# A change to a kernel

A Trainium2 kernel in raw Bass. Each change is traced through the code before it is run; then its result is given, and at the end why.

## The inputs

The reference program's inputs, by name, type and shape:

~~~text
x: float32 [625, 1024]
src: int32 [10625]
dst: int32 [10625]
edge_type_8: int32 [10625]
edge_weight: float32 [10625]
L0_gnn_W: float32 [1024, 1024]
L0_mix_Wq: float32 [1024, 1024]
L0_mix_Wk: float32 [1024, 1024]
L0_mix_Wv: float32 [1024, 1024]
L0_mix_proj: float32 [1024, 256]
L0_ffn_router_w: float32 [1024, 16]
L0_ffn_router_b: float32 [16]
L0_ffn_w_gate: float32 [16, 1024, 1408]
L0_ffn_w_up: float32 [16, 1024, 1408]
L0_ffn_w_down: float32 [16, 1408, 1024]
L0_ffn_sw_gate: float32 [1024, 1408]
L0_ffn_sw_up: float32 [1024, 1408]
L0_ffn_sw_down: float32 [1408, 1024]
L1_gnn_weight: float32 [8, 1024, 1024]
L1_gnn_root: float32 [1024, 1024]
L1_gnn_bias: float32 [1024]
L1_gnn_w_gate: float32 [2048, 1024]
L1_gnn_b_gate: float32 [1024]
L1_mix_Wqkv: float32 [1024, 3072]
L1_mix_bqkv: float32 [3072]
L1_mix_Wout: float32 [1024, 1024]
L1_mix_bout: float32 [1024]
L1_mix_omega: float32 [64, 256]
L1_ffn_w_router: float32 [1024, 8]
L1_ffn_w1: float32 [8, 1024, 64]
L1_ffn_w3: float32 [8, 1024, 64]
L1_ffn_w2: float32 [8, 64, 1024]
L1_ffn_ws1: float32 [1024, 64]
L1_ffn_ws3: float32 [1024, 64]
L1_ffn_ws2: float32 [64, 1024]
~~~

## The kernel

This version passes the check below. Parts that the changes do not touch are left out, as marked.

~~~python
import concourse.bass as bass
from concourse import mybir
ALU = mybir.AluOpType
ACT = mybir.ActivationFunctionType
F32 = mybir.dt.float32
F32R = mybir.dt.float32r
BF16 = mybir.dt.bfloat16
I32 = mybir.dt.int32
U32 = mybir.dt.uint32
U16 = mybir.dt.uint16
I16 = mybir.dt.int16
AX = mybir.AxisListType.X
N, D, T, TP = 625, 1024, 5, 125
NT, H = 628, 314
KD = D // 128
EC = 85
NCH, NBK = 123, 40
NG, GC = 32, 3
NW = NG * GC
# ... lines 20 to 28 left out
        self.name, self.sem, self.step, self.n, self.at = name, nc.alloc_semaphore(name), step, 0, {}
    def up(self, *keys):
        self.n += self.step
        for k in keys:
            self.at[k] = self.n
        return self.sem, self.step
# ... lines 35 to 42 left out
class Line:
    def __init__(self, e, counting):
        self.e, self.counting, self.had = e, counting, {}
    def wait_ge(self, sig, *key):
        v = sig.n if not key else sig.at.get(key[0], 0) if self.counting else sig.at[key[0]]
        if v > self.had.get(sig.name, 0):
            self.e.wait_ge(sig.sem, v)
            self.had[sig.name] = v
class Banks:
# ... lines 52 to 58 left out
    def count(self):
        n = [0] * 8
        for key, got in self.group.items():
            for i, b in enumerate(got):
# ... lines 63 to 65 left out
                self.emptied[b].at["all", key, i] = n[b]
    def take(self, key, n=1, wide=1):
        got, at = [], self.next
# ... lines 69 to 79 left out
        for i, b in enumerate(got):
            for j in range(wide):
                self.last[b + j] = (self.emptied[b], ("all", key, i))
        self.group[key] = got
        return got
    def before(self, key, i=None):
        return self.need[key][i] if i is not None else [x for y in self.need[key] for x in y]
    def out(self, key, i=0, tag=None):
        self.outs.setdefault((key, i), []).append(tag)
        return self.emptied[self.group[key][i]].sem, 1
    def done(self, key, i=0, tag=None):
        return self.emptied[self.group[key][i]], (key, i, tag)
    def empty(self, key, i=0):
        return self.emptied[self.group[key][i]], ("all", key, i)
# ... lines 94 to 101 left out
class Chunk:
    def __init__(self, key, src, n, region, keep=None, pool=False, raw=None):
        self.key, self.src, self.n, self.region, self.keep, self.pool, self.raw = key, src, n, region, keep, pool, raw
class Weights:
    def __init__(self, m):
        self.m, self.all, self.of = m, [], {}
    def add(self, key, src, n, region, **how):
        self.of[key] = len(self.all)
        self.all.append(Chunk(key, src, n, region, **how))
    def place(self, raws, rings):
        for r in range(3):
            mine = [c for c in self.all if c.region == r]
            was, held, slot, i = {}, {}, 0, 0
            for c in mine:
# ... lines 116 to 118 left out
                c.raw_over, was[c.raw] = was.get(c.raw), c
                c.at = self.m[c.raw][:, 0:c.n]
                if c.keep:
                    c.hi, c.lo, c.over, c.slot = *c.keep, None, None
# ... lines 123 to 125 left out
                c.over, held[c.slot] = held.get(c.slot), c
                c.hi, c.lo = self.m[c.slot + "_h"][:, 0:c.n], self.m[c.slot + "_l"][:, 0:c.n]
        self.rings = rings
    def due(self, key, done):
        i = self.of[key]
        r = self.all[i].region
        end = min(i + len(self.rings[r]), len(self.all))
        while self.all[end - 1].region != r:
            end -= 1
        return self.all[done:end]
class Memory:
# ... lines 137 to 139 left out
    def at(self, name, off, n, dt=F32):
        assert off % 32 == 0 and off + n * (2 if dt in (BF16, U16, I16) else 4) <= self.size, (name, off, n)
        return self.nc.alloc_sbuf_tensor_at(name, [128, n], dt, offset=self.base + off)[:, :]
# ... lines 143 to 152 left out
def ts(e, out, x, s1, s2, op0, op1=None):
    return e.tensor_scalar(out, x, s1, s2, op0) if op1 is None else e.tensor_scalar(out, x, s1, s2, op0, op1)
def stt(e, out, x, s, y, op0, op1):
    return e.scalar_tensor_tensor(out=out, in0=x, scalar=s, in1=y, op0=op0, op1=op1)
# ... lines 157 to 164 left out
class Program:
    def __init__(self, nc, a, out):
# ... lines 167 to 171 left out
        self.d_edges = nc.dram_tensor("scr_edges", (128 * NCH, 4), F32).ap()
# ... lines 173 to 184 left out
        self.ident, self.iota = m["cst"][:, 0:128], m["cst"][:, 128:128 + NT]
# ... lines 186 to 189 left out
    def memory(self, nc):
# ... lines 191 to 200 left out
        def at(name, off, n, dt=F32):
            m[name] = M.at(name, off, n, dt)
        def pair(name, off, n):
            at(name + "_h", off, n, F32R)
            at(name + "_l", off + (n * 4 + 31) // 32 * 32, n, F32R)
# ... lines 206 to 312 left out
        small("cst", 128 + NT)
# ... lines 314 to 331 left out
        at("none", B, NCH * 4)
        at("se", B, NW * 4)
        pair("sw", B + 1984, NW)
        at("off", B + 2752, NG, I32)
# ... lines 336 to 359 left out
        for n in ("lg", "pr", "o1", "o2", "q1"):
# ... lines 361 to 377 left out
    def landed(self, name):
        name = "landed_" + name
        if name not in self.sigs:
            self.sigs[name] = Sig(self.nc, name, 16)
        return self.sigs[name]
    def weights(self):
# ... lines 384 to 387 left out
        for i in range(2):
            W.add(("proj", i), a["proj"][i], 1024, 0, keep=kept("proj", i, 1024), pool=i == 1)
        for n in ("Wk", "Wq"):
            for o in range(KD):
                if n == "Wk":
# ... lines 393 to 400 left out
        W.add(("om", 0), a["om"], 512, 0, keep=kept("om", 0, 512))
# ... lines 402 to 452 left out
        W.add(("rw1", 0), a["rw1"], 1024, 2, keep=(m["rwp"], m["rwp"]))
        for j in range(NF1 - 1):
            if j:
                W.add(("w1", j), a["w1"][j], 1024, 2)
            else:
                W.add(("w1", j), a["w1"][j], 1024, 2, keep=(m["w1p_h"], m["w1p_l"]))
# ... lines 459 to 465 left out
        self.last0 = [c.key for c in W.all if c.region == 0][-1]
        self.last_es2 = [c.key for c in W.all if c.region == 1 and c.slot == "es2"][-1]
        self.last1 = [c.key for c in W.all if c.region == 1][-1]
# ... lines 469 to 510 left out
        self.a_attention(q)
        self.a_relations(q)
        self.a_gate(q)
        self.a_layernorm(q, 3)
        self.a_ffn(q)
    def vector(self, e):
        q = Line(e, self.counting)
        self.split = 0
        self.v_features(q)
        self.v_mix0(q)
        self.v_adjacency(q)
        self.v_spread(q)
        self.v_layernorm(q, 1)
        self.v_experts(q)
        self.v_layernorm(q, 2)
        self.v_attention(q)
        self.v_relations(q)
        self.v_gate(q)
        self.v_layernorm(q, 3)
        self.v_ffn(q)
    def gpsimd(self, e):
        q = Line(e, self.counting)
        self.p_sort(q)
        self.p_adjacency(q)
        self.p_experts(q)
        self.p_low(q, ("qkv", 8))
        self.p_keep(q)
        self.p_tallies(q)
        self.p_relations(q)
        self.p_gate(q)
    def sync(self, e):
        q = Line(e, self.counting)
        a, m = self.a, self.m
# ... lines 544 to 555 stand in the diff
            if 0 <= n < 24:
                self.s_store_tallies(q, self.tallies(blocks[n][2]))
            if c.raw_over:
                q.wait_ge(*self.low(c.raw_over.key))
            elif c.region == 1 and c.raw in ("er0", "er1"):
                q.wait_ge(self.s("x_plus_xn"), T - 1)
                q.wait_ge(self.landed("placed"), 2 * T - 1)
            elif c.region == 1:
                q.wait_ge(self.s("product"), self.last0)
                q.wait_ge(*self.low(self.last0))
            elif c.region == 2:
                q.wait_ge(*self.low(self.last1))
            dst = c.at.rearrange("p (k c) -> p k c", k=c.src.shape[1]) if len(c.src.shape) == 3 else c.at
            e.dma_start(dst, c.src).then_inc(*self.landed(c.raw).up(c.key))
        ov = self.out.rearrange("(t p) d -> p t d", p=TP)
        q.wait_ge(*self.ps.done(("w2", 0), T - 1))
        for i, j in shares(TP):
            e.dma_start(ov[i:j, :, 0:512], rows(self.x, T)[i:j, :, 0:512]).then_inc(*self.landed("out0").up(0))
        for t in range(T):
            q.wait_ge(*self.ps.done(("w2", 1), t))
            for i, j in shares(TP):
                e.dma_start(ov[i:j, t, 512:1024], rows(self.x, T)[i:j, t, 512:1024]).then_inc(*self.landed("out1").up(0))
        for h in range(2):
            q.wait_ge(self.landed(f"out{h}"), 0)
        e.nop()
    def low(self, key):
        return self.s("low_by_gpsimd" if self.W.all[self.W.of[key]].pool else "low"), key
    def a_high(self, q, key):
        for c in self.W.due(key, self.split):
            q.wait_ge(self.landed(c.raw), c.key)
            self.a_place(q, c)
            q.e.activation(c.hi, c.at, ACT.Copy).then_inc(*self.s("high").up(c.key))
            self.split += 1
# ... lines 589 to 610 left out
    def t_chunk(self, q, key):
        c = self.W.all[self.W.of[key]]
# ... lines 613 to 634 left out
    def t_trn(self, q, key, name="T"):
# ... lines 636 to 673 left out
                        q.wait_ge(*emptied)
                c = slice(j * 512, (j + 1) * 512)
                ins = mm3(q.e, [self.ps.one(bs[t], TP)], lhs(k, t), [(hi[:, c], lo[:, c])], k == 0, k == nk - 1)
                if k == nk - 1:
                    ins.then_inc(*self.s("product").up((*group, "t", t), key))
                elif at == len(steps) - 1:
                    ins.then_inc(*self.s("product").up(key))
                if slot is not None:
                    self.t_tally(q, slot + 10 * i + at)
        self.ps.held = set()
    def v_add_x1(self, q, group, h, t):
        c = slice(t * D + h * 512, t * D + (h + 1) * 512)
        q.wait_ge(self.s("product"), (*group, "t", t))
        q.wait_ge(*self.xd)
        tt(q.e, self.x[:, c], self.ps.one(self.ps.group[group][t], TP), self.x[:, c], ALU.add).then_inc(*self.ps.out(group, t))
    def v_add_x(self, q, group, h, stats=None):
        for t in range(T):
            self.v_add_x1(q, group, h, t)
            if stats is not None:
                q.wait_ge(*self.ps.done(group, t))
                self.v_stats(q, stats, t, h)
                self.v_aggregate(q, t)
        self.xd = self.ps.done(group, T - 1)
    def v_stats(self, q, L, t, c):
        o = self.m["st"][0:TP, t * 12 + c * 6:t * 12 + c * 6 + 6]
        i = self.m["x"][0:TP, t * D + c * 512:t * D + (c + 1) * 512]
        q.e.bn_stats(o, i).then_inc(*self.s("stats").up((L, t, c)))
        self.stats_at = (L, t, c)
    def v_aggregate(self, q, t):
        q.wait_ge(self.s("stats"), self.stats_at)
        q.e.bn_aggr(self.m["mv"][0:TP, 2 * t:2 * t + 2], self.m["st"][0:TP, t * 12:(t + 1) * 12]).then_inc(*self.s("deviation").up())
    def t_features(self, q):
# ... lines 706 to 715 stand in the diff
        bs = ps.group[n]
        if o == 0:
            for emptied in ps.before(n):
                q.wait_ge(*emptied)
            for i in range(2):
                q.wait_ge(*self.low(("proj", i)))
        hi, lo = self.t_chunk(q, (n, o))
        for k in range(KD):
            R = [(m["proj_h"][:, k * 256:(k + 1) * 256], m["proj_l"][:, k * 256:(k + 1) * 256])]
            c = slice(k * 128, (k + 1) * 128)
            ins = mm3(e, [ps.one(bs[o // 2], 128, (o % 2) * 256, 256)], (hi[:, c], lo[:, c]), R, k == 0, k == KD - 1)
        ins.then_inc(*self.s("product").up((n, o)))
    def t_count(self, q, name, nb, scan):
        e, m, ps = q.e, self.m, self.ps
        tot = scan[0:TP, EC - 1:nb * EC:EC]
        b, = ps.take(("counts", name), 1)
        for emptied in ps.before(("counts", name)):
            q.wait_ge(*emptied)
        q.wait_ge(self.s("sorted"), (name, "scan"))
        q.wait_ge(self.s("sorted"), "trib")
        mm(e, ps.one(b, TP, 0, nb), m["trib"][0:TP, 0:TP], tot, True, True)
        mm(e, ps.one(b, TP, 64, nb), m["oneb"][0:TP, 0:TP], tot, True, True).then_inc(*self.s("sort_sums").up(name))
    def t_chunk_ends(self, q):
        e, m, ps = q.e, self.m, self.ps
# ... lines 740 to 746 stand in the diff
        for i in pieces:
            q.wait_ge(self.s("product"), (n, 2 * i + 1 if n == "Wk" else KD - 1))
            c = slice(i * 512, (i + 1) * 512)
            q.e.activation(self.m[name + "_h"][:, c], self.ps.one(self.ps.group[n][i]), ACT.Copy).then_inc(*self.ps.out(n, i, "high"))
    def v_keep(self, q, n, name, pieces=range(4)):
        for i in pieces:
            c = slice(i * 512, (i + 1) * 512)
            q.wait_ge(*self.ps.done(n, i, "high"))
            lo_of(q.e, self.m[name + "_l"][:, c], self.ps.one(self.ps.group[n][i]), self.m[name + "_h"][:, c]).then_inc(*self.ps.out(n, i, "low"))
    def a_features(self, q):
        q.wait_ge(self.s("row_of_zeros"), 0)
        q.e.activation(self.m["r1"][0:1, :], self.m["zrow"][0:1, 0:T], ACT.Sqrt).then_inc(*self.s("root").up("table"))
        for i in range(2):
            self.a_high(q, ("proj", i))
        for o in range(KD - 3):
            self.a_high(q, ("Wk", o))
        self.a_deviation(q, 0)
        for t in range(2):
            self.a_normalize(q, 0, t)
        self.a_high(q, ("Wk", KD - 3))
# ... lines 767 to 781 stand in the diff
        e, m, S = q.e, self.m, self.s("sorted")
        srcf, dstf, typf, w_, bk, blk = (m[n][0:TP, :] for n in ("srcf", "dstf", "typf", "w", "bk", "blk"))
        e.memset(m["none"], -1.0).then_inc(*S.up("none"))
        e.memset(m["ones"].bitcast(F32), 1.0).then_inc(*S.up("ones"))
        e.memset(m["oneb"], 1.0).then_inc(*S.up("oneb"))
        e.memset(m["zrow"], 0.0).then_inc(*self.s("row_of_zeros").up(0))
        q.wait_ge(self.landed("src"), 0)
        e.tensor_copy(srcf, m["ei"][0:TP, 0:EC]).then_inc(*S.up("srcf"))
        q.wait_ge(self.landed("dst"), 0)
        e.tensor_copy(dstf, m["ei"][0:TP, EC:2 * EC]).then_inc(*S.up("dstf"))
        q.wait_ge(self.landed("edge_type_8"), 0)
        e.tensor_copy(typf, m["ei"][0:TP, 2 * EC:]).then_inc(*S.up("typf"))
        q.wait_ge(S, "srcf")
        ts(e, blk, srcf, float(TP), None, ALU.is_ge).then_inc(*S.up())
        for j in range(2, T):
            q.wait_ge(S)
            stt(e, blk, srcf, float(TP * j), blk, ALU.is_ge, ALU.add).then_inc(*S.up("blk"))
        dat = m["dat"][0:TP, :].rearrange("p (c f) -> p c f", f=4)
        q.wait_ge(S)
        stt(e, dat[:, :, 0], blk, -float(TP), srcf, ALU.mult, ALU.add)
        e.tensor_copy(dat[:, :, 1], dstf)
        q.wait_ge(self.landed("edge_weight"), 0)
        e.tensor_copy(dat[:, :, 2], w_)
        e.tensor_copy(dat[:, :, 3], typf).then_inc(*S.up("dat"))
        q.wait_ge(self.landed("cst"), 0)
        self.v_buckets(q, T, blk, "wsoh")
        self.v_rank(q, "weighted", 0, T, "wsoh", "wssc")
        q.wait_ge(self.landed("tri"), 0)
        e.tensor_copy(m["trib"], m["tri"]).then_inc(*S.up("trib"))
        self.v_low(q, ("proj", 0))
        self.v_low(q, ("proj", 1))
        end, base = self.v_ends(q, "weighted", T, 1, 128 * GC, "wssc")
        self.v_placed(q, "weighted", 0, T, base)
# ... lines 815 to 827 stand in the diff
                self.v_stats(q, 0, t, c)
            self.v_aggregate(q, t)
            if 0 < t < T - 1:
# ... lines 831 to 836 stand in the diff
           bucket.unsqueeze(1).to_broadcast([TP, nb, EC]), ALU.is_equal).then_inc(*self.s("sorted").up())
    def v_rank(self, q, name, a, b, soh, ssc):
        c = slice(a * EC, b * EC)
        q.wait_ge(self.s("sorted"))
        q.e.tensor_tensor_scan(self.m[ssc][0:TP, c], self.m["oneb"][0:TP, 0:1].to_broadcast([TP, (b - a) * EC]), self.m[soh][0:TP, c],
                               0.0, ALU.mult, ALU.add).then_inc(*self.s("sorted").up((name, "scan")))
    def v_ends(self, q, name, nb, parts, size, scan):
        e, m, ps, S = q.e, self.m, self.ps, self.s("sorted")
        nch, end, base, n32, one, had = (m[n][0:TP, i:i + nb] for n, i in (("lg", 0), ("lg", NBK), ("pr", 0), ("n32", 0), ("o1", 0), ("o2", 0)))
        by = lambda z: z.rearrange("p (z b) -> p z b", z=parts)
        group = ("counts", name)
        b = ps.group[group][0]
        before, total = ps.one(b, TP, 0, nb), ps.one(b, TP, 64, nb)
        own = m[scan][0:TP, EC - 1:nb * EC:EC]
        e.memset(one, 1.0).then_inc(*S.up())
        q.wait_ge(self.s("sort_sums"), name)
        e.tensor_copy(end, total).then_inc(*S.up())
        tt(e, had, before, own, ALU.add).then_inc(*S.up())
        q.wait_ge(S)
        e.tensor_copy(nch, end).then_inc(*S.up())
        e.tensor_copy(base, before).then_inc(*ps.out(group))
        q.wait_ge(S)
        q.wait_ge(*ps.done(group))
        tt(e, by(nch)[:, :, 1:], by(end)[:, :, 1:], by(end)[:, :, 0:nb // parts - 1], ALU.subtract).then_inc(*S.up())
        tt(e, by(base)[:, :, 1:], by(base)[:, :, 1:], by(had)[:, :, 0:nb // parts - 1], ALU.subtract).then_inc(*S.up())
        q.wait_ge(S)
        ts(e, nch, nch, 1.0, 1.0 / size, ALU.max, ALU.mult).then_inc(*S.up())
        q.wait_ge(S)
        ts(e, n32, nch, 0.5 - 0.5 / size, None, ALU.add).then_inc(*S.up())
        q.wait_ge(S)
        e.tensor_copy(nch, n32).then_inc(*S.up())
        q.wait_ge(S)
        e.tensor_tensor_scan(end, one, nch, 0.0, ALU.mult, ALU.add).then_inc(*S.up())
        q.wait_ge(S)
        tt(e, nch, end, nch, ALU.subtract).then_inc(*S.up())
        q.wait_ge(S)
        ts(e, nch, nch, float(size), -1.0, ALU.mult, ALU.add).then_inc(*S.up())
        q.wait_ge(S)
        tt(e, base, base, nch, ALU.add).then_inc(*S.up())
        return end, base
    def v_placed(self, q, name, a, b, base):
        e, m, S = q.e, self.m, self.s("sorted")
# ... lines 879 to 889 left out
    def v_index(self, q, pos, tmp, nch, idx, key):
        e, S = q.e, self.s("sorted")
        idx = idx[0:TP, :]
        q.wait_ge(S)
        ts(e, idx, pos, 1.0 / 128, 1.0 / 256 - 0.5, ALU.mult, ALU.add).then_inc(*S.up())
# ... lines 895 to 897 left out
        stt(e, pos, tmp, -128.0, pos, ALU.mult, ALU.add).then_inc(*S.up())
        q.wait_ge(S)
        stt(e, pos, pos, float(nch), tmp, ALU.mult, ALU.add).then_inc(*S.up())
        q.wait_ge(S)
        e.tensor_copy(idx, pos).then_inc(*S.up(key))
    def v_sort(self, q, step):
        e, m, S = q.e, self.m, self.s("sorted")
        typf, bk, blk = (m[n][0:TP, :] for n in ("typf", "bk", "blk"))
        if step == 0:
            q.wait_ge(self.s("mix0_sums"), ("qf", 1))
            stt(e, bk, typf, float(T), blk, ALU.mult, ALU.add).then_inc(*S.up())
            self.v_buckets(q, NBK, bk, "soh")
        if step == 1:
            self.v_rank(q, "related", 0, NBK // 2, "soh", "ssc")
        if step == 2:
            self.v_rank(q, "related", NBK // 2, NBK, "soh", "ssc")
        if step == 3:
            self.ends = self.v_ends(q, "related", NBK, 2, 128, "ssc")
        if step == 4:
            self.v_placed(q, "related", 0, NBK // 2, self.ends[1])
        if step == 5:
            self.v_positions(q, "related", NBK // 2, bk)
        if step == 6:
            self.v_placed(q, "related", NBK // 2, NBK, self.ends[1])
        if step == 7:
            self.v_positions(q, "related", NBK // 2, blk)
            q.wait_ge(S)
            tt(e, bk, bk, blk, ALU.add).then_inc(*S.up())
            self.v_index(q, bk, blk, NCH, m["idx"], "idx")
        if step == 8:
            cl = m["o2"][0:NCH, 0:NBK]
            q.wait_ge(self.landed("bcol"), 0)
            ts(e, cl, m["lg"][0:NCH, NBK:2 * NBK], m["bcol"][0:NCH, 33:34], None, ALU.is_le).then_inc(*S.up())
            q.wait_ge(S)
            e.tensor_reduce(m["m5"][0:NCH, 0:1], cl, AX, ALU.add).then_inc(*S.up())
            q.wait_ge(S)
            ts(e, m["dg"][0:NCH, :], self.ident[0:NCH, 0:NCH + 1], m["m5"][0:NCH, 0:1], None, ALU.mult).then_inc(*S.up("chunk ends"))
        if step == 9:
            q.wait_ge(self.s("sort_sums"), "chunks")
            e.tensor_copy(m["bkr"], self.ps.one(self.ps.group["chunks"][0], 128, 0, NCH + 1)).then_inc(*self.ps.out("chunks"))
    def p_sort(self, q):
        e, m = q.e, self.m
# ... lines 940 to 955 stand in the diff
        for c in range(part * 10, min(part * 10 + 10, EC)):
            to = bass.IndirectOffsetOnAxis(ap=self.m["idx"][0:TP, c:c + 1].bitcast(U32), axis=0)
            q.e.indirect_dma_start(self.d_edges, to, self.m["dat"][0:TP, 4 * c:4 * c + 4], None).then_inc(*self.landed("edges").up(c))
    def layernorm_of(self, L):
        return ([self.m["xn"][0:TP, t * D:(t + 1) * D] for t in range(T)] if L == 1 else
                [self.m[f"lnx{t}"][0:TP, :] for t in range(T)] if L in (0, 2) else [self.m[f"lnt{t}"][0:TP, :] for t in range(T)]), L == 0
    def T_free(self, q, L):
        if L == 1:
            q.wait_ge(self.s("aggregated"), T - 1)
        elif L == 2:
            q.wait_ge(self.s("product"), self.last1)
        elif L == 3:
            q.wait_ge(self.s("product"), ("zgate", 1, 1, 3))
    def t_layernorm(self, q, L):
        for t in range(T):
            self.t_turn_norm(q, L, t)
    def t_turn_norm(self, q, L, t):
        e, ps = q.e, self.ps
        buf, _ = self.layernorm_of(L)
        key = ("ln", L, t)
        bs = ps.take(key, 2)
        for emptied in ps.before(key):
            q.wait_ge(*emptied)
        q.wait_ge(self.s("normalized"), (L, t))
        for k in range(KD):
            ins = e.transpose(ps.one(bs[k // 4], 128, (k % 4) * TP, TP), buf[t][:, k * 128:(k + 1) * 128], self.ident[0:TP, 0:TP])
        ins.then_inc(*self.s("turned_norm").up((L, t)))
    def a_deviation(self, q, L):
        q.wait_ge(self.s("deviation"), (L, "var"))
        q.e.activation(self.m["r1"][0:TP, :], self.m["r0"][0:TP, :], ACT.Sqrt).then_inc(*self.s("root").up(L))
    def a_norm(self, q, L, t):
        q.wait_ge(self.s("normalized"), (L, t))
        q.wait_ge(*self.low(("Wk", 1)))
        q.wait_ge(*self.low(("Wk", KD - 1)))
        q.e.activation(rows(self.m["nat_h"][0:TP, :], T)[:, t, :], self.layernorm_of(L)[0][t], ACT.Copy).then_inc(*self.s("norm_high").up((L, t)))
    def a_normalize(self, q, L, t):
        m = self.m
        q.wait_ge(self.s("deviation"), (L, "shift"))
        q.e.activation(self.layernorm_of(L)[0][t], rows(self.x, T)[:, t, :], ACT.Identity, bias=m["shift"][0:TP, t:t + 1],
                       scale=m["nrm"][0:TP, t:t + 1]).then_inc(*self.s("normalized").up((L, t)))
    def a_layernorm(self, q, L):
        self.a_deviation(q, L)
        for t in range(T):
            self.a_turned_norm(q, L, t)
    def a_turned_norm(self, q, L, t):
        ps = self.ps
        Th = self.m["T_h"].rearrange("p (k n) -> p k n", k=KD)
        q.wait_ge(self.s("turned_norm"), (L, t))
        self.T_free(q, L)
        for j in range(2):
            src = ps.one(ps.group["ln", L, t][j], 128, 0, 4 * TP).rearrange("p (k n) -> p k n", k=4)
            q.e.activation(Th[:, 4 * j:4 * j + 4, t * TP:(t + 1) * TP], src, ACT.Copy).then_inc(*ps.out(("ln", L, t), j, "high"))
    def v_layernorm(self, q, L):
        e, m, ps = q.e, self.m, self.ps
        buf, keep = self.layernorm_of(L)
        S = self.s("deviation")
# ... lines 1012 to 1014 left out
        ts(e, r0, m["mv"][0:TP, 1:2 * T:2], EPS, None, ALU.add).then_inc(*S.up((L, "var")))
        q.wait_ge(self.s("root"), L)
        e.reciprocal(r2, r1).then_inc(*S.up())
        q.wait_ge(S)
        tt(e, r1, r2, r2, ALU.mult).then_inc(*S.up())
        q.wait_ge(S)
        tt(e, r1, r1, r0, ALU.mult).then_inc(*S.up())
        q.wait_ge(S)
        ts(e, r1, r1, -0.5, 1.5, ALU.mult, ALU.add).then_inc(*S.up())
        q.wait_ge(S)
        tt(e, rs, r2, r1, ALU.mult).then_inc(*S.up())
        if keep:
            q.wait_ge(S)
            stt(e, m["shift"][0:TP, :], m["mv"][0:TP, 0:2 * T:2], -1.0, rs, ALU.mult, ALU.mult).then_inc(*S.up((L, "shift")))
            for o in range(KD - 3, KD - 1):
                self.v_low(q, ("Wk", o))
        nh, nl = rows(m["nat_h"][0:TP, :], T), rows(m["nat_l"][0:TP, :], T)
        Th = m["T_h"].rearrange("p (k n) -> p k n", k=KD)
        Tl = m["T_l"].rearrange("p (k n) -> p k n", k=KD)
        self.T_free(q, L)
        e.memset(Th[:, :, N:NT].bitcast(I32), 0)
        e.memset(Tl[:, :, N:NT].bitcast(I32), 0)
        def norm(t):
            if L:
                self.T_free(q, L)
            q.wait_ge(S)
            ts(e, buf[t], x[:, t, :], m["mv"][0:TP, 2 * t:2 * t + 1], rs[:, t:t + 1], ALU.subtract, ALU.mult).then_inc(*self.s("normalized").up((L, t)))
        def norm_low(t):
            q.wait_ge(self.s("norm_high"), (L, t))
            lo_of(e, nl[:, t, :], buf[t], nh[:, t, :]).then_inc(*self.s("norm_low").up((L, t)))
        if not keep:
            for t in range(2):
                norm(t)
# ... lines 1048 to 1055 stand in the diff
                c = (slice(0, 128), slice(4 * j, 4 * j + 4), slice(t * TP, (t + 1) * TP))
# ... lines 1057 to 1063 stand in the diff
        return self.ps.done(("ln", L, T - 1), 1, "low")
    def elu_pieces(self):
        m, ps = self.m, self.ps
        out = []
        for t in range(T):
            c = slice(t * 256, (t + 1) * 256)
            out.append((("kf", t), 0, lambda t=t: ps.one(ps.group["kf", t][0], TP, 0, 256), m["hx0"][0:TP, 0:256], m["hx1"][0:TP, 0:256],
                        m["kf_h"][0:TP, c], m["kf_l"][0:TP, c]))
        for c2 in range(2):
            for h in range(2):
                c = slice(c2 * NT + h * H, c2 * NT + (h + 1) * H)
                out.append((("qf", c2), h, lambda c2=c2, h=h: ps.one(ps.group["qf", c2][0] + h, 128, 0, H), m["hx0"][:, 0:H], m["hx1"][:, 0:H],
                            m["qf_h"][:, c], m["qf_l"][:, c]))
        return out
    def t_mix0(self, q):
        e, m, ps = q.e, self.m, self.ps
        S = self.s("mix0_sums")
        q.wait_ge(*ps.done("Wk", 3, "low"))
        for t in range(T):
            b, = ps.take(("kf", t), 1)
            for emptied in ps.before(("kf", t)):
                q.wait_ge(*emptied)
            for j in range(2):
                q.wait_ge(*ps.done(("ln", 0, t), j, "low"))
            for k in range(KD):
                R = [(m["g_h"][:, k * 256:(k + 1) * 256], m["g_l"][:, k * 256:(k + 1) * 256])]
                ins = mm3(e, [ps.one(b, TP, 0, 256)], self.Tt(k, t), R, k == 0, k == KD - 1)
            ins.then_inc(*S.up(("kf", t)))
        ps.take("Wq", 4)
        for o in range(KD):
            self.t_feature(q, "Wq", o)
        q.wait_ge(self.s("elu_low"), ("kf", T - 1, 0))
# ... lines 1096 to 1131 left out
            for c in range(2):
                L = self.Tt(c, t, "qf")
                for j in range(2):
                    ins = mm(e, ps.one(b, TP, t * 100, 100), L[j], m["ones"][:, 0:100], c == 0 and j == 0, c == 1 and j == 1)
        ins.then_inc(*S.up("zs"))
        self.t_chunk_ends(q)
    def t_num(self, q, h, t):
        m, ps = self.m, self.ps
        key = ("num", h, t)
        b, = ps.take(key, 1)
        for emptied in ps.before(key):
            q.wait_ge(*emptied)
        q.wait_ge(*ps.done("kv", 3, "low"))
        for c in range(2):
            w = slice(c * 1024 + h * 512, c * 1024 + (h + 1) * 512)
            ins = mm3(q.e, [ps.one(b, TP)], self.Tt(c, t, "qf"), [(m["kv0_h"][:, w], m["kv0_l"][:, w])], c == 0, c == 1)
        ins.then_inc(*self.s("mix0_sums").up(key))
    def a_elu(self, q, piece):
        self.a_elu_exp(q, piece)
        self.a_elu_high(q, piece)
    def a_elu_exp(self, q, piece):
        group, h, _, x0, x1, hi, _ = piece
        q.wait_ge(self.s("elu_min"), (*group, h))
        if self.elu_before(group, h):
            q.wait_ge(self.s("elu_low"), self.elu_before(group, h))
            q.wait_ge(self.s("elu_high"), self.elu_before(group, h))
        q.e.activation(x1, x0, ACT.Exp).then_inc(*self.s("elu_exp").up((*group, h)))
    def a_elu_high(self, q, piece):
        group, h, _, x0, x1, hi, _ = piece
        q.wait_ge(*self.ps.done(group, 0, h))
        q.e.activation(hi, x1, ACT.Copy).then_inc(*self.s("elu_high").up((*group, h)))
    def a_mix0(self, q):
        e, m, ps = q.e, self.m, self.ps
        pieces = self.elu_pieces()
        self.a_high(q, ("Wq", 0))
        for o in range(KD):
            if o < T:
                self.a_elu_exp(q, pieces[o])
            self.a_high(q, ("Wq", o))
            if o < T:
                self.a_elu_high(q, pieces[o])
        self.a_keep(q, "Wq", "gq")
        for k in range(KD):
            q.wait_ge(self.s("mix0_sums"), ("xk", k))
            e.activation(m["xk_h"][:, k * 256:(k + 1) * 256], ps.one(ps.group["xk", k][0], 128, 0, 256), ACT.Copy).then_inc(*ps.out(("xk", k), 0, "high"))
        for piece in pieces[T:]:
            self.a_elu(q, piece)
        for h in range(2):
            for i in range(4):
                self.a_high(q, ("W0", h, i))
            for t in range(T):
                q.wait_ge(self.s("product"), ("W0", h, "t", t))
                e.activation(self.spread(h, t)[0], ps.one(ps.group["W0", h][t], TP), ACT.Copy).then_inc(*ps.out(("W0", h), t, "high"))
        for k in range(KD):
            self.a_high(q, ("WvT", k))
        for i in range(4):
            q.wait_ge(self.s("product"), ("WvT", KD - 1))
            e.activation(m["kv0_h"][:, i * 512:(i + 1) * 512], ps.one(ps.group["kv"][i]), ACT.Copy).then_inc(*ps.out("kv", i, "high"))
        q.wait_ge(self.s("row_of_zeros"), 0)
        e.dma_start(self.ei[0:E0 * C0, :].rearrange("(p r) (c d) -> p (r c) d", p=112, d=128),
                    m["zrow"][0:112, :].unsqueeze(1).to_broadcast([112, 112, 128])).then_inc(*self.landed("no_tokens").up(0))
    def spread(self, h, t):
        c = slice(t * D + h * 512, t * D + (h + 1) * 512)
        return self.m["nat_h"][0:TP, c], self.m["nat_l"][0:TP, c]
    def elu_before(self, group, h):
        keys = [(*p[0], p[1]) for p in self.elu_pieces()]
        i = keys.index((*group, h))
        return keys[i - 1] if i else None
    def v_elu(self, q, piece):
        self.v_elu_min(q, piece)
        self.v_elu_sum(q, piece)
    def v_elu_min(self, q, piece):
        group, h, src, x0, x1, hi, lo = piece
        key = (*group, h)
        if not self.elu_before(group, h):
            q.wait_ge(self.s("turned_norm"), (0, T - 1))
            q.wait_ge(self.s("norm_high"), (0, T - 1))
# ... lines 1209 to 1212 left out
        ts(q.e, x0, src(), 0.0, None, ALU.min).then_inc(*self.s("elu_min").up(key))
    def v_elu_sum(self, q, piece):
        e, ps = q.e, self.ps
        group, h, src, x0, x1, hi, lo = piece
        key = (*group, h)
        q.wait_ge(self.s("elu_exp"), key)
        stt(e, x1, src(), 0.0, x1, ALU.max, ALU.add).then_inc(*ps.out(group, 0, h))
# ... lines 1220 to 1222 left out
    def v_mix0(self, q):
        e, m, ps = q.e, self.m, self.ps
        pieces = self.elu_pieces()
        self.v_low(q, ("Wq", 0))
        for o in range(KD):
            if o < T:
                self.v_elu_min(q, pieces[o])
            self.v_low(q, ("Wq", o))
            if o < T:
                self.v_elu_sum(q, pieces[o])
        self.v_keep(q, "Wq", "gq")
# ... lines 1234 to 1237 left out
        for piece in pieces[T:]:
# ... lines 1239 to 1266 left out
        ts(e, nrm, ps.one(ps.group["zs"][0], TP, 0, 500)[:, 0:500:100], 1e-8, None, ALU.add).then_inc(*ps.out("zs"))
# ... lines 1268 to 1272 left out
    def v_num(self, q, h, t):
        c = slice(t * D + h * 512, t * D + (h + 1) * 512)
        key = ("num", h, t)
        q.wait_ge(self.s("mix0_sums"), key)
        q.wait_ge(self.s("over_sum"), 0)
        stt(q.e, self.x[:, c], self.ps.one(self.ps.group[key][0], TP), self.m["nrm"][0:TP, t:t + 1], self.x[:, c], ALU.mult, ALU.add).then_inc(*self.ps.out(key))
        self.xd = self.ps.done(key)
    def t_adjacency(self, q):
        e, m, ps = q.e, self.m, self.ps
        for g in range(NG):
# ... lines 1283 to 1305 left out
    def v_targets(self, q, c):
# ... lines 1307 to 1311 left out
        ts(q.e, self.m[f"od{c % 14}"], self.iota, self.m["se"][:, 4 * c + 1:4 * c + 2], None, ALU.is_equal).then_inc(*self.s("targets").up(c))
    def v_adjacency(self, q):
        e, m, ps, regs = q.e, self.m, self.ps, self.regs
        for g in range(NG):
# ... lines 1316 to 1319 left out
            if g % 8 == 0:
                q.wait_ge(self.s("sorted"), "off")
                e.reg_load(regs, m["off"][0:1, g:g + 8])
# ... lines 1323 to 1330 left out
    def p_adjacency(self, q):
# ... lines 1332 to 1335 left out
        for c in range(NW):
# ... lines 1337 to 1340 left out
            e.tensor_scalar(m[f"lc{c % 12}"], self.iota[:, 0:128], se[:, c, 0:1], None, ALU.is_equal).then_inc(*self.s("sources").up(c))
# ... lines 1342 to 1354 left out
    def a_spread(self, q):
        e, m = q.e, self.m
        for t in range(T):
            q.wait_ge(*self.ps.done(("weight", NG - 1)))
# ... lines 1359 to 1429 left out
    def v_route(self, q, R, step):
        e, m, ps, S = q.e, self.m, self.ps, self.s("routed")
# ... lines 1432 to 1436 left out
        if step == 0:
# ... lines 1438 to 1441 left out
            ins = ts(e, lt, src, m["bcol"][:, 32:33], None, ALU.add) if R == 0 else e.tensor_copy(lt, src)
# ... lines 1443 to 1470 left out
        if step == 4:
# ... lines 1472 to 1474 left out
            iot = self.iota[0:TP, 0:ne].unsqueeze(1).to_broadcast([TP, T, ne])
            for k, n in enumerate(("o1", "o2")):
# ... lines 1477 to 1486 left out
    def v_chosen(self, q):
        e, m, S = q.e, self.m, self.s("routed")
# ... lines 1489 to 1493 left out
        ts(e, m5, m5, 1e-9, None, ALU.add).then_inc(*S.up())
# ... lines 1495 to 1498 left out
        tt(e, m["cb"][0:TP, :], m["o1"][0:TP, :], m["o2"][0:TP, :], ALU.add).then_inc(*S.up((0, "chosen")))
    def v_places(self, q, step):
        e, m, ps, S = q.e, self.m, self.ps, self.s("routed")
        pf, wi, sd, sg, sdp = (m[n][0:TP, :] for n in ("pos", "wi", "sd", "sg_", "sdp"))
        r3 = lambda z: z.rearrange("p (t k) -> p t k", t=T)
        if step == 6:
            q1, pos = m["q1"][0:TP, :], r3(pf)
            q.wait_ge(self.s("place_sums"), 0)
            for k, n in enumerate(("o1", "o2")):
# ... lines 1508 to 1511 left out
        if step == 7:
            i8k = m["i8f"][0:TP, :].rearrange("p (t e) -> p t e", t=T)[:, :, 0:2]
            q.wait_ge(S)
            ts(e, wi, pf, float(C0) - 0.5, None, ALU.is_lt)
            stt(e, r3(sg), i8k, float(C0), r3(pf), ALU.mult, ALU.add)
            ts(e, sdp, self.iota[0:TP, 0:2 * T], float(TP), m["bcol"][0:TP, 33:34], ALU.mult, ALU.add).then_inc(*S.up())
            q.wait_ge(S)
            ts(e, sdp, sdp, float(E0 * C0), None, ALU.add).then_inc(*S.up())
# ... lines 1520 to 1527 left out
            ts(e, pf, pf, float(C0 - 1), None, ALU.min).then_inc(*S.up())
            q.wait_ge(S)
            stt(e, r3(sg), i8k, float(C0), r3(pf), ALU.mult, ALU.add).then_inc(*S.up())
# ... lines 1531 to 1753 left out
    def v_experts(self, q):
# ... lines 1755 to 1794 left out
        end = len(self.units)
        for i in range(u, end - 2):
            self.v_unit(q, i)
            if i == end - 4:
                for t in range(3):
                    self.v_combine(q, t)
        self.v_low(q, ("swd", self.units[end - 2][1], 0, 0))
        for t in range(3, T):
            self.v_combine(q, t)
        for i in range(end - 2, end):
# ... lines 1805 to 1813 left out
    def v_combine(self, q, t):
        m = self.m
        c = slice(t * D, (t + 1) * D)
        for k in range(2):
# ... lines 1818 to 1821 left out
            stt(q.e, self.x[:, c], m[f"yg{i % 7}"][0:TP, :], m["vs"][0:TP, i:i + 1], self.x[:, c], ALU.mult, ALU.add).then_inc(*self.s("combined").up(i))
# ... lines 1823 to 1877 left out
    def a_sign(self, q, c):
# ... lines 1879 to 1883 left out
        q.e.activation(self.m[f"bod{c % 8}"], self.iota, ACT.Sign, bias=self.m["bias"][:, c:c + 1]).then_inc(*self.s("chunk_signs").up(c))
    def v_tally(self, q, c):
# ... lines 1886 to 1890 left out
        for i, cut, src in self.tally_halves(c):
            if c:
                q.wait_ge(*ps.done(("tally", c - 1), i))
                ins = stt(q.e, acc[:, cut], was[:, cut], m["same"][:, c:c + 1], src, ALU.mult, ALU.add)
# ... lines 1895 to 1898 left out
    def v_slots(self, q):
        e, m, S = q.e, self.m, self.s("slots")
# ... lines 1901 to 1905 left out
        stt(e, slot, self.iota[:, 0:NCH], float(NBK + 1), bkr, ALU.add, ALU.subtract).then_inc(*S.up())
# ... lines 1907 to 1911 left out
        ts(e, m["brows"], slot, 128.0, None, ALU.mult).then_inc(*S.up("rows"))
    def p_tallies(self, q):
# ... lines 1914 to 1917 left out
        e.dma_start(m["seb"], self.d_edges.rearrange("(p c) f -> p (c f)", p=128)).then_inc(*self.landed("chunks_again").up(0))
        q.wait_ge(self.landed("chunks_again"), 0)
        for c in range(NCH):
# ... lines 1921 to 1929 left out
            e.tensor_scalar(m[f"blc{c % 5}"], self.iota[:, 0:128], seb[:, c, 0:1], None, ALU.is_equal).then_inc(*self.s("chunk_sources").up(c))
    def p_low(self, q, key):
        c = self.W.all[self.W.of[key]]
# ... lines 1933 to 1982 left out
        key = ("k", p, s)
# ... lines 1984 to 1993 left out
        key = ("q", p, s)
# ... lines 1995 to 2004 left out
        key = ("kv", p, s)
# ... lines 2006 to 2018 left out
        key = ("kw", p, s)
# ... lines 2020 to 2028 left out
        key = ("out", p, s)
# ... lines 2030 to 2037 left out
    def pieces(self, kind, p, s):
# ... lines 2039 to 2047 left out
    def a_feature(self, q, kind, p, s):
# ... lines 2049 to 2054 left out
        for i, (c, src) in enumerate(self.pieces(kind, p, s)):
# ... lines 2056 to 2058 left out
    def v_feature(self, q, kind, p, s):
        m, ps = self.m, self.ps
        dst, cut, et = self.feature_of(kind, p, s)
        n = len(self.pieces(kind, p, s))
# ... lines 2063 to 2163 left out
    def v_out(self, q, p, s):
# ... lines 2165 to 2169 left out
        ts(q.e, rt[num], self.ps.two(self.ps.group["out", p, s][0], den), 1e-6, None, ALU.add).then_inc(*self.ps.out(("out", p, s), 0, "den"))
# ... lines 2171 to 2180 left out
    def v_attention(self, q):
# ... lines 2182 to 2215 left out
        ts(e, m["bias"], m["seb"].rearrange("p (c f) -> p c f", f=4)[:, :, 1], -1.0, -0.5, ALU.mult, ALU.add).then_inc(*self.s("chunk_bias").up(0))
# ... lines 2217 to 2261 left out
        for b, key, slot in self.blocks():
# ... lines 2263 to 2279 left out
        for b, key, slot in self.blocks():
# ... lines 2281 to 2316 left out
    def v_sums(self, q, r):
# ... lines 2318 to 2322 left out
        ts(e, over, ps.one(ps.group["in", r][0], TP, 0, 8 * T)[:, 0:8 * T:8], 2.0, None, ALU.max).then_inc(*ps.out(("in", r)))
        q.wait_ge(*ps.done(("in", r)))
        e.reciprocal(over, over).then_inc(*self.s("over_count").up(r))
        for h in range(2):
            for t in range(T):
# ... lines 2328 to 2332 left out
                stt(e, u, ps.one(ps.group[key][0], TP), over[:, t:t + 1], u, ALU.mult, ALU.add).then_inc(*ps.out(key))
# ... lines 2334 to 2370 left out
        steps, to = rows(m[f"steps{r % 2}"], T), rows(self.counts(r), T)
# ... lines 2372 to 2431 left out
        key = ("turned_u", t)
# ... lines 2433 to 2610 left out
    def v_weighted(self, q):
        e, m, S = q.e, self.m, self.s("routed")
        ne = 8
        cwa = m["cwa"][0:TP, :].rearrange("p (t e) -> p t e", t=T)
        o1, o2 = (m[n][0:TP, 0:T * ne].rearrange("p (t e) -> p t e", t=T) for n in ("o1", "o2"))
# ... lines 2616 to 2619 left out
        tt(e, o1, o1, o2, ALU.add).then_inc(*S.up())
        q.wait_ge(S)
        stt(e, cwa[:, :, 0:8], pr, 2.0 / 3.0, o1, ALU.mult, ALU.mult).then_inc(*S.up((1, "cwa")))
def _arrays(i):
# ... lines 2624 to 2632 left out
    cst = np.zeros((128, 128 + NT), np.float32)
    cst[:, 0:128] = np.eye(128)
    cst[:, 128:128 + NT] = np.arange(NT)[None, :]
# ... lines 2636 to 2653 left out
    r = {
        "x": f["x"], "cst": cst, "tri": tri, "src": f["src"], "dst": f["dst"], "edge_type_8": f["edge_type_8"],
        "edge_weight": f["edge_weight"], "bcol": bc, "om": om2,
        "proj": f["L0_mix_proj"].reshape(2, 4, 128, 256).transpose(0, 2, 1, 3).reshape(2, 128, 1024),
        "Wk": cb(f["L0_mix_Wk"]), "Wq": cb(f["L0_mix_Wq"]), "WvT": f["L0_mix_Wv"].T, "W0": f["L0_gnn_W"],
# ... lines 2659 to 2681 left out
~~~

## The check

Each version is built for the chip and then run in the instruction-level simulator with its race detector on. The run must end, and the outputs must be finite and agree with the reference within bounds. A version can fail by a data race, a semaphore race, a deadlock, NaN or inf, wrong values, a read of memory that it has not written, or a refusal by the build. The simulator fills memory that was never written with NaN and refuses most reads of bytes that still belong to an earlier tile.

## Change 1, to the kernel above

~~~diff
--- before.py
+++ after.py
@@ -544,12 +544,15 @@
         blocks = self.blocks()
         for i, n in enumerate(("src", "dst", "edge_type_8")):
             e.dma_start(m["ei"][0:TP, i * EC:(i + 1) * EC], a[n].rearrange("(p c) -> p c", p=TP)).then_inc(*self.landed(n).up(0))
-        e.dma_start(m["cst"], a["cst"]).then_inc(*self.landed("cst").up(0))
+        e.dma_start(m["cst"][:, 128:176], a["cst"][:, 128:176]).then_inc(*self.landed("cst").up(0))
         e.dma_start(m["w"][0:TP, :], a["edge_weight"].rearrange("(p c) -> p c", p=TP)).then_inc(*self.landed("edge_weight").up(0))
         e.dma_start(m["bcol"], a["bcol"]).then_inc(*self.landed("bcol").up(0))
         e.dma_start(m["tri"], a["tri"]).then_inc(*self.landed("tri").up(0))
         for c in self.W.all:
-            for t in {("Wk", 2): (0, 1), ("Wk", 3): (2,), ("Wk", 4): (3,), ("Wk", 5): (4,)}.get(c.key, ()):
+            if c.key == ("Wk", 6):
+                for i, j in ((0, 128), (176, 128 + NT)):
+                    e.dma_start(m["cst"][:, i:j], a["cst"][:, i:j]).then_inc(*self.landed("cst").up("all"))
+            for t in {("Wk", 2): (0, 1, 2), ("Wk", 3): (3,), ("Wk", 4): (4,)}.get(c.key, ()):
                 for i, j in shares(TP):
                     e.dma_start(rows(self.x, T)[i:j, t, :], a["x"][t * TP + i:t * TP + j, :]).then_inc(*self.landed(f"x{t}").up(0))
             n = self.W.of[c.key] - self.W.of["root", 0, 0] - 4
@@ -706,10 +709,12 @@
         self.t_count(q, "weighted", T, self.m["wssc"])
         self.ps.held = set(self.ps.take("Wk", 4))
         for o in range(KD):
-            for t in {6: (0, 1), 7: (2, 3)}.get(o, ()):
+            for t in {6: (0,), 7: (1, 2)}.get(o, ()):
+                q.wait_ge(self.landed("cst"), "all")
                 self.t_turn_norm(q, 0, t)
             self.t_feature(q, "Wk", o)
-        self.t_turn_norm(q, 0, T - 1)
+        for t in range(3, T):
+            self.t_turn_norm(q, 0, t)
         self.ps.held = set()
     def t_feature(self, q, n, o):
         e, m, ps = q.e, self.m, self.ps
@@ -740,7 +745,7 @@
         b, = ps.take("chunks", 1)
         for emptied in ps.before("chunks"):
             q.wait_ge(*emptied)
-        q.wait_ge(self.landed("cst"), 0)
+        q.wait_ge(self.landed("cst"), "all")
         q.wait_ge(self.s("sorted"), "chunk ends")
         mm(e, ps.one(b, 128, 0, NCH + 1), m["ones"][0:NCH, :], m["dg"][0:NCH, :], True, True).then_inc(*self.s("sort_sums").up("chunks"))
     def a_keep(self, q, n, name, pieces=range(4)):
@@ -767,15 +772,14 @@
         for t in range(2, 4):
             self.a_normalize(q, 0, t)
         self.a_high(q, ("Wk", KD - 2))
-        for t in range(2):
+        self.a_turned_norm(q, 0, 0)
+        self.a_normalize(q, 0, T - 1)
+        for t in range(1, 3):
             self.a_turned_norm(q, 0, t)
-        self.a_normalize(q, 0, T - 1)
-        self.a_keep(q, "Wk", "g", range(2))
-        for t in range(2, 4):
-            self.a_turned_norm(q, 0, t)
-        self.a_keep(q, "Wk", "g", range(2, 3))
+        self.a_keep(q, "Wk", "g", range(3))
+        self.a_turned_norm(q, 0, 3)
+        self.a_keep(q, "Wk", "g", range(3, 4))
         self.a_turned_norm(q, 0, T - 1)
-        self.a_keep(q, "Wk", "g", range(3, 4))
         for t in range(T):
             self.a_norm(q, 0, t)
     def v_features(self, q):
@@ -815,13 +819,6 @@
         self.v_positions(q, "weighted", T, bk)
         self.v_index(q, bk, w_, NW, m["widx"], "widx")
         self.v_low(q, ("Wk", 1))
-        off, at = m["off"][0:1, :], m["o2"][0:1, 0:NG]
-        ts(e, at, self.iota[0:1, 0:NG], end[0:1, 0:1], None, ALU.is_ge).then_inc(*S.up())
-        for b in range(1, T - 1):
-            q.wait_ge(S)
-            stt(e, at, self.iota[0:1, 0:NG], end[0:1, b:b + 1], at, ALU.is_ge, ALU.add).then_inc(*S.up())
-        q.wait_ge(S)
-        ts(e, off, at, float(NT), None, ALU.mult).then_inc(*S.up("off"))
         for t in range(T):
             q.wait_ge(self.landed(f"x{t}"), 0)
             for c in range(2):
@@ -831,6 +828,13 @@
                 self.v_low(q, ("Wk", t + 1))
         self.xd = self.s("stats"), self.stats_at
         self.v_layernorm(q, 0)
+        off, at = m["off"][0:1, :], m["o2"][0:1, 0:NG]
+        ts(e, at, self.iota[0:1, 0:NG], end[0:1, 0:1], None, ALU.is_ge).then_inc(*S.up())
+        for b in range(1, T - 1):
+            q.wait_ge(S)
+            stt(e, at, self.iota[0:1, 0:NG], end[0:1, b:b + 1], at, ALU.is_ge, ALU.add).then_inc(*S.up())
+        q.wait_ge(S)
+        ts(e, off, at, float(NT), None, ALU.mult).then_inc(*S.up("off"))
     def v_buckets(self, q, nb, bucket, soh):
         q.wait_ge(self.s("sorted"))
         tt(q.e, self.m[soh][0:TP, :].rearrange("p (b c) -> p b c", b=nb), self.iota[0:TP, 0:nb].unsqueeze(2).to_broadcast([TP, nb, EC]),
@@ -940,16 +944,18 @@
         q.wait_ge(self.s("sorted"), "none")
         wedges = self.d_wedges.rearrange("(p c) f -> p (c f)", p=128)
         e.dma_start(wedges, m["none"][:, 0:NW * 4]).then_inc(*self.landed("no_edges").up(0))
-        e.dma_start(self.d_edges.rearrange("(p c) f -> p (c f)", p=128), m["none"]).then_inc(*self.landed("no_edges").up(1))
         self.p_low(q, ("proj", 1))
         self.p_low(q, ("Wk", 1))
         q.wait_ge(self.s("sorted"), "widx")
         q.wait_ge(self.s("sorted"), "dat")
-        q.wait_ge(self.landed("no_edges"), 1)
+        q.wait_ge(self.landed("no_edges"), 0)
         for c in range(EC):
+            if c == 30:
+                e.dma_start(self.d_edges.rearrange("(p c) f -> p (c f)", p=128), m["none"]).then_inc(*self.landed("no_edges").up(1))
             to = bass.IndirectOffsetOnAxis(ap=m["widx"][0:TP, c:c + 1].bitcast(U32), axis=0)
             e.indirect_dma_start(self.d_wedges, to, m["dat"][0:TP, 4 * c:4 * c + 4], None).then_inc(*self.landed("weighted_edges").up(c))
         q.wait_ge(self.landed("weighted_edges"), EC - 1)
+        q.wait_ge(self.landed("no_edges"), 1)
         e.dma_start(m["se"], wedges).then_inc(*self.landed("sorted_edges").up(0))
     def p_scatter(self, q, part):
         q.wait_ge(self.s("sorted"), "idx")
@@ -1048,8 +1054,8 @@
         for t in range(T):
             if t + 2 < T and not keep:
                 norm(t + 2)
-            if keep and t in (2, 4):
-                self.v_keep(q, "Wk", "g", range(t - 2, t // 2 + 1))
+            if keep and t > 2:
+                self.v_keep(q, "Wk", "g", (range(3), range(3, 4))[t - 3])
             for j in range(2):
                 key = ("ln", L, t)
                 src = ps.one(ps.group[key][j], 128, 0, 4 * TP).rearrange("p (k n) -> p k n", k=4)
@@ -1057,7 +1063,6 @@
                 q.wait_ge(*ps.done(key, j, "high"))
                 lo_of(e, Tl[c], src, Th[c]).then_inc(*ps.out(key, j, "low"))
         if keep:
-            self.v_keep(q, "Wk", "g", range(3, 4))
             for t in range(T):
                 norm_low(t)
     def T_ready(self, L):
~~~

### Trace

1. Hunks in order.
- `sync`: the early `cst` load shrinks to columns 128:176 (`landed_cst` 16). Columns 0:128 and 176:756 load before `Wk 6` (32, then 48, key "all"). The loads of x2, x3 and x4 move one chunk earlier.
- `t_features`: `ln 0` before o=6, `ln 1` and `ln 2` before o=7, `ln 3` and `ln 4` after; it waits for "all".
- `t_chunk_ends`: waits for "all".
- `a_features`: order of `a_turned_norm`, `a_normalize` and `a_keep`.
- `v_features`: the `off` block (`o2`, `lg`, `off`, signal `sorted`) moves behind `v_layernorm`.
- `p_sort`: the fill of `d_edges` from `none` moves to c == 30, with split waits on `no_edges`.
- `v_layernorm`: `v_keep` pieces 0 to 2 before t=3, piece 3 before t=4; the trailing one is removed.

2. Columns needed early. `iota` starts at cst column 128, so 128:176 holds iota 0..47. `v_buckets` reads `iota[0:TP, 0:nb]` with nb = 5, later 40; `off` reads 0:32. Both fit 48. The vector waits `landed("cst"), 0`, value 16, before the first `v_buckets`. Slices of the DMA are plain 2-D on both sides with 48, 128 and 580 columns.

3. Can the vector's wait for 16 be met by later increments? The Trainium skill's DMA page says that two DMAs sharing a semaphore in flight can fill a lower count together. The late loads are issued at `Wk 6`, behind any `raw_over` waits of the chunks up to `Wk 5`. If Wk 5 or an earlier chunk reuses the raw buffer of `proj 0`, sync waits for that low half; `self.v_low(q, ("proj", 0))` follows the vector's cst wait, so the first DMA has landed. The raw ring length is left out; the printed chunks put Wk 5 at index 7, so a ring of at most seven closes it if all these chunks take their raw buffers from the ring. A larger ring is not shown.

4. Does the identity arrive before use? `t_turn_norm` reads `self.ident[0:TP, 0:TP]`. At o=6 the tensor waits for 48, all three DMAs in full. Later transposes on that queue follow that wait. `dg` in `v_sort` step 8 reads ident 0:124 on the vector, with only a wait for 16 of its own; but the vector has already waited `ps.done(key, j, "high")`, the scalar before that waited `turned_norm`, and the tensor before that waited "all". That chain also covers the full `iota` in `v_targets`.

5. What about GpSimd? `p_adjacency` reads `self.iota[:, 0:128]`, cst columns 128:256, of which 176:256 now come late. Printed waits in `p_sort` are "none", "widx", "dat", edges and no-edges; "widx" precedes the stats and gives only the first 48 columns. The waits at the head of `p_adjacency` and in its loop are left out, so an order with the late load cannot be read off. This is an open risk rather than a finding.

6. x loads and deadlock in sync. x0, x1, x2 go out before Wk2, x3 before Wk3, x4 before Wk4: each at or before its former place, so the vector's `landed(f"x{t}")` waits are met no later. The late cst loads add no wait on sync. The tensor's "all" wait depends on sync passing Wk5, whose product it already needed for o=5.

7. PSUM banks. The take sequence stays counts, Wk(4), ln0 to ln4, so bank assignment is unchanged. Four banks are held by Wk, leaving four: ln0 and ln1 fill them, ln2 reuses ln0's, ln3 ln1's, ln4 ln2's. Within a bank "high" and then "low" increments remain in the same group order.

8. Does the new interleaving lock? Trip o=6: ln0 needs `normalized (0,0)`, issued by the scalar before `a_high(Wk 5)`. The scalar then does Wk 6 high, with whatever lookahead `due` gives, then `turned 0`. Trip o=7: ln1 goes to its own banks; ln2 waits for ln0's high (scalar, `turned 0`) and low (vector t=0, which needs only that high). Next the scalar does normalize 4, turned 1, turned 2; the tensor supplies ln2 before Wk 7. Then `a_keep range(3)` waits for products 1, 3, 5, all earlier than o=6.

9. Last trips. The vector at t=2 finishes ln2's low before `v_keep(range(3))`, so ln4's banks can empty. The tensor runs Wk 7, then ln3 (needs ln1 low, vector t=1). The scalar after keep 0..2 does turned 3, keep 3 (product Wk 7, already before ln3), turned 4. The vector's t=3 needs keep 0..2 high, then ln3 high; t=4 needs keep 3 high, then ln4 high. Each waits on something already behind it in the other queue; no cycle.

10. Bank conflicts and readers of g. Keep 0..2 read Wk banks 0 to 2 while Wk 6 and 7 write bank 3 (`bs[o // 2]`); keep 3 waits for product 7. `t_mix0` waits for `ps.done("Wk", 3, "low")`, and earlier pieces precede it on the vector. ln4's low now comes after that, but each kf group waits on both `("ln", 0, t)` lows. Pieces 2 and 3 of g are written one transpose earlier; whether g shares bytes with lnx3 or lnx4 is left out.

11. The moved `off` block. `end` is `lg` columns 40:45, last written in `v_ends`; the next printed writer is `v_ends` for "related", in `v_mix0`, after this block. `o2` was `had`, whose reader was waited on. The operands are ordered by `q.wait_ge(S)` in `v_index`. `v_adjacency` waits for "off" and comes later. The block's local `S` is still the `sorted` signal, since `v_layernorm` has its own.

12. The moved fill. `none` is B..B+1968 and `se` B..B+1536, so they share bytes. The load of `se` now follows `q.wait_ge(self.landed("no_edges"), 1)`, value 32, so the source has been read. The wait for 16 precedes the issue of the second DMA, so no other increment can meet it. `sw` starts at B+1984, clear of `none`. `p_scatter` into `d_edges` comes after that 32 wait on GpSimd.

13. Weighing. No certain fault is visible: schedule, banks, `off` and `none` all close. The riskiest new access is GpSimd's read of iota 48..127; its order rests on lines left out, and a missing one would be a data race. The lesser doubt is the raw ring behind the 16 wait. The vector's comparable reads are closed by the tensor's `q.wait_ge(self.landed("cst"), "all")`. The forecast is a pass, with a data race as the main alternative.

Verdict before the run: it passes the check (chance of passing: 62 in 100).

### Result

The version failed with a semaphore race.

~~~text
SemaphoreRace: SP (I-26037) increments semaphore 113:landed_cst from 16 to 32 and is not ordered after DVE (I-20205)'s wait for it >= 16, which can be met by SP (I-26015) (incremented it to 16) and also by this update: on hardware the wait may pass after either.
~~~

## Trying a fix

The message says that the vector's wait for landed_cst >= 16 counts the early load of columns 128:176, but SP's late load, 16 to 32, can also meet it. `sync` issues both late loads at `("Wk", 6)` with no wait for the early one, and the `raw_over` waits that step 3 leaned on likely do not order them. Change 1 set this off by putting three loads on one semaphore. A repair must order the uncounted increments after the counted one: SP waits for key 0 before the late loads. A second semaphore would serve too, but needs another allocation. The same split leaves `p_adjacency` reading `self.iota[:, 0:128]`, columns up to 256, with no printed wait for the late load. GpSimd therefore needs the key "all", as the tensor has.

~~~diff
--- before.py
+++ after.py
@@ -551,4 +551,5 @@
         for c in self.W.all:
             if c.key == ("Wk", 6):
+                q.wait_ge(self.landed("cst"), 0)
                 for i, j in ((0, 128), (176, 128 + NT)):
                     e.dma_start(m["cst"][:, i:j], a["cst"][:, i:j]).then_inc(*self.landed("cst").up("all"))
@@ -1335,4 +1336,5 @@
             tt(e, o, ps.two(ps.group["weight", g][0], slice(0, TP)), o, ALU.add).then_inc(*ps.out(("weight", g)))
     def p_adjacency(self, q):
+        q.wait_ge(self.landed("cst"), "all")
         e, m = q.e, self.m
         se = m["se"].rearrange("p (c f) -> p c f", f=4)
~~~

SP's wait places both late increments after the 16 that the vector counted, and the waits for 48 count every increment, so the semaphore race closes. The early load depends on nothing later, and SP likely reaches Wk 6 without help from `p_adjacency`, so no deadlock is expected. The remaining risk is a hidden data race from the moved blocks, such as g written earlier over bytes of a layernorm buffer in left-out lines. A pass is more likely than not. Chance of passing: 77 in 100.

The patched version passed the check.

The run confirms that SP's wait orders both late increments after the 16 that the vector counted; nothing was run on a chip. That cures the fault, but SP can no longer issue the late loads, or anything behind them, before the early one lands. "A repair must order the uncounted increments after the counted one" is too narrow: after the vector's wait would also do. "GpSimd therefore needs" guesses at left-out lines, and no run tested that hunk alone.

## Why change 1 failed

For a wait for at least a count, an uncounted increment is safe when it is ordered after the wait, or after the increments that the wait counted. The message gives the first form, and the second is settled from the tools' source. Before the change one DMA raised the semaphore, to 16.

The Trainium skill's DMA page gives the harm on a chip: a later DMA's early engine completions can fill the count. How likely that is here is not run.

The trace in hindsight. Step 3 asked the right question and left it open: its protection rests on a raw ring of at most seven, whose length is not shown, and on which chunk `c.raw_over` names. The message shows that no such wait gave the order. Step 13 then carried this open condition only as "the lesser doubt" and forecast a pass, with a data race as the main alternative; that weighing was the mistake.

The diff shows `up("all")` on `landed("cst")` in a loop that runs twice, while the printed `v_features` keeps its wait for key 0. Together they called for a proof from printed lines, either that the vector's wait comes before the late loads or that the early load has landed before SP issues them.

Step 13 ranked GpSimd's `iota` read above this. The first run stopped at the semaphore and shows nothing on that read, and the patched version adds a wait there, so its pass does not show whether the left-out lines already ordered it. Step 12's claim about `no_edges` is sound, since its own wait for 16 precedes the second issue on the same queue.

To carry over. When one DMA is split into pieces on the same semaphore and an old wait keeps the first count, find what orders each later piece's increment after that old wait or after the increments that it counts. A wait on the issuing queue can give that order; a ring reuse whose condition is not shown does not prove it.
